# A change to a kernel

A Trainium2 kernel in raw Bass. Each change is traced through the code before it is run; then its result is given, and at the end why.

## The inputs

From the reference program:

~~~python
kernel_name = 'mk_adj_resnorm_d2_adj_r2_282e44'
~~~

The reference program's inputs, by name, type and shape:

~~~text
x: float32 [8, 1024, 128]
adj: float32 [1024, 1024]
L0_gnn_W1: float32 [128, 256]
L0_gnn_W2: float32 [256, 512]
L0_gnn_W3: float32 [512, 128]
L1_gnn_Wg0: float32 [128, 128]
L1_gnn_bg0: float32 [128]
L1_gnn_Wg1: float32 [128, 128]
L1_gnn_bg1: float32 [128]
L1_gnn_Wih: float32 [4, 512, 128]
L1_gnn_Whh: float32 [4, 512, 128]
L1_gnn_bih: float32 [4, 512]
L1_gnn_bhh: float32 [4, 512]
~~~

## The kernel

This version passes the check below. Parts that the changes do not touch are left out, as marked.

~~~python
from collections import namedtuple
from contextlib import ExitStack
import numpy as np
import concourse.bass as bass
import concourse.mybir as mybir
F32 = mybir.dt.float32
F32R = mybir.dt.float32r
I32 = mybir.dt.int32
ALU = mybir.AluOpType
ACT = mybir.ActivationFunctionType
P = 128
BANK = 512
BANKS = 8
HI, LO = 0, 1
# ... lines 15 to 21 left out
OPEN_BLOCK = PER_BLOCK * RUN
def node_order(n):
    return np.arange(n).reshape(n // BLOCKS, BLOCKS).T.reshape(n)
def build(nc, x, adj_t, w1, w2, w3, wg0, bg0, wg1, bg1, wih_t, whh_t, bih, bhh, xn, out):
    B, N, F = x.shape[0], P * x.shape[2], x.shape[3]
    H1, H2 = w1.shape[1], w2.shape[1]
    MT = N // P
    QUARTER = MT // 2
    HALVES = N // BANK
    K2, K3 = H1 // P, H2 // P
    PAIRS = B // 2
# ... lines 33 to 35 left out
    with ctx:
# ... lines 37 to 42 left out
        def sb(name, shape, dt, at=None):
# ... lines 44 to 47 left out
        adj = sb("adj", [P, 2, MT, N], F32R, adj_at)
        node_at = place(8 * KB)
        node = sb("node", [P, 2, N], F32R, node_at)
        node_raw = sb("node_raw", [P, N], F32, node_at + 4 * N)
        big_at = place(32 * KB)
        t7 = sb("t7", [P, 7, 2, BANK], F32R, big_at)
        t7_raw = sb("t7_raw", [P, 7, 2, BANK], F32, big_at)
        h2 = sb("h2", [P, 2, 2, K3, BANK], F32R, big_at)
        node_b = sb("node_b", [P, 2, N], F32R, big_at)
        adj_raw = sb("adj_raw", [P, MT, N], F32, big_at)
# ... lines 58 to 66 left out
        w0_raw = sb("w0_raw", [P, H1 + K2 * H2 + K3 * F], F32, r2_at)
# ... lines 68 to 70 left out
        s3t = sb("s3t", [P, 2, N], F32, s3t_at)
        s3_diff = sb("s3_diff", [P, QUARTER, BANK], F32, s3t_at)
# ... lines 73 to 76 left out
        w2s = sb("w2s", [P, 2, K2, H2], F32R, w0_at + 8 * H1)
        w3s = sb("w3s", [P, K3, 2, F], F32R, w0_at + 8 * (H1 + K2 * H2))
        sx_at = place(48 * KB)
        sx = sb("sx", [P, 3, 2, QUARTER, BANK], F32R, sx_at)
        sx_raw = sb("sx_raw", [P, 3, 2, QUARTER, BANK], F32, sx_at)
# ... lines 82 to 84 left out
        xb = sb("xb", [P, B, MT, F], F32, xb_at)
# ... lines 86 to 139 left out
        xb_in = sem("xb_in")
        block_sum = sem("block_sum")
        x_diff = sem("x_diff")
        adj_in = [sem(f"adj_in{m}") for m in range(MT)]
        w1_in = sem("w1_in")
        w0_in = sem("w0_in")
# ... lines 146 to 151 left out
        sq_done = sem("sq_done")
        sq_act = sem("sq_act")
        adj_used = sem("adj_used")
        a_mm, a_hi, a_lo = sem("a_mm"), sem("a_hi"), sem("a_lo")
        a_ln = sem("a_ln")
        b_mm, b_hi, b_lo = sem("b_mm"), sem("b_hi"), sem("b_lo")
        acc_step = sem("acc_step")
        acc_hi, acc_lo = sem("acc_hi"), sem("acc_lo")
        sum_mm, sum_hi, sum_lo = sem("sum_mm"), sem("sum_hi"), sem("sum_lo")
# ... lines 161 to 173 left out
        open_set = sem("open_set")
        out_early, out_done = sem("out_early"), sem("out_done")
        out_part = [sem("out_part0"), sem("out_part1"), sem("out_part2")]
        rows_done = [sem("rows_done0"), sem("rows_done1")]
        A3 = MT // 2
# ... lines 179 to 194 stand in the diff
                   + w1_names(1, 0, 2) + ["0 s3 1"] + w1_names(1, 2, 4)
# ... lines 196 to 222 stand in the diff
        LO_ONE = (["1 T1 sum", "1 B11", "0 s3t 1", "1 T2 sum", "1 T1", "1 T4 sum", "1 T2", "1 T3 sum", "1 B22", "1 q",
                   "1 T3", "1 B21", "1 T4", "1 r"] + lo_second(1, *LO_C) + ["s3 0 0", "s3 1 0", "1 s3t 1", "s3 0 1", "s3 1 1"])
# ... lines 225 to 233 stand in the diff
                           "0 T3", "0 B21", "0 T4", "0 r"]
        LO_NEXT = LO_START + lo_second(0, *LO_C) + LO_TAIL
        LO_LAST = LO_START + lo_second(0, *LO_C) + LO_ONE + ["n x"]
        TABLES = {"mm": (MM_FIRST, MM_NEXT, MM_NEXT), "hi": (HI_FIRST, HI_NEXT, HI_LAST),
# ... lines 238 to 241 left out
        def begun_at(kind, it):
            first, following, _ = TABLES[kind]
# ... lines 244 to 253 left out
        def total_of(kind):
            return begun_at(kind, PAIRS - 1) + len(TABLES[kind][2])
# ... lines 256 to 280 left out
        def bank(name):
            return ps[:, BANK_OF[name], :]
        def c_block(e, name, part):
            n = {"C11": (0, 0), "C12": (1, 0), "C21": (0, 1), "C22": (1, 1)}[name]
            cols = slice(n[1] * BANK, (n[1] + 1) * BANK)
            if e == "x":
                if part == "raw":
# ... lines 288 to 293 stand in the diff
        B_MM = 8
        GB = 6
        def splits(slot):
            return slot < B - 1
        def units_of(slot):
# ... lines 299 to 426 left out
        def ahead(what, slot, turn, more=0):
# ... lines 428 to 459 left out
        def high_count(slot, k):
            first = slot
# ... lines 462 to 509 left out
        def f32(ap):
            return ap.bitcast(F32)
        block = ctx.enter_context(nc.Block())
        @block.sync
        def _(sp):
# ... lines 515 to 532 left out
            def load_pair(of):
                src = x[2 * of:2 * of + 2] if isinstance(of, int) else x[bass.ds(of * 2, 2)]
                sp.dma_start(xp[:], src.rearrange("b p t c -> p b t c")).then_inc(xp_in, 16)
            def store_pair(of):
                dst = xn[2 * of:2 * of + 2] if isinstance(of, int) else xn[bass.ds(of * 2, 2)]
# ... lines 538 to 551 left out
            sp.wait_ge(xn_out, 16 * (PAIRS - 1))
            load_pair(PAIRS - 1)
            sp.wait_ge(a_mm, reached("mm", PAIRS - 1, "1 P4"))
            for b in range(B - 2):
                sp.dma_start(xb[:, b], xn[b]).then_inc(xb_in, 16)
            sp.dma_start(lw_raw[:, 0:SKIPS, :], wih_t.rearrange("s f g -> f s g")).then_inc(lw_in, 16)
            sp.dma_start(lw_raw[:, SKIPS:, :], whh_t[1:].rearrange("s f g -> f s g")).then_inc(lw_in, 16)
            sp.wait_ge(a_mm, reached("mm", PAIRS - 1, "1 s3 1"))
            for m in range(MT):
                sp.dma_start(adj_raw[:, m, :], adj_t[m * P:(m + 1) * P, :]).then_inc(adj_in[m], 16)
            with sp.Fori(0, OUT_BEFORE_LATE) as b:
                sp.wait_ge(out_ready, b + 2)
                sp.dma_start(out[bass.ds(b, 1)].rearrange("b p t c -> p (b t) c"),
                             xb[:, bass.ds(b, 1)].rearrange("p b t c -> p (b t) c")).then_inc(out_early, 16)
            for b in range(OUT_BEFORE_LATE, B - 1):
# ... lines 567 to 570 left out
                sp.dma_start(out[b], xb[:, b]).then_inc(out_done, 16)
            for v, (t0, t1) in enumerate(LAST_PARTS):
                sp.wait_ge(out_part[v], 1)
                sp.dma_start(out[B - 1][:, t0:t1, :],
                             xb[:, B - 1, t0:t1, :]).then_inc(out_done, 16)
            sp.wait_ge(out_early, 16 * OUT_BEFORE_LATE)
            sp.wait_ge(out_done, 16 * (B - 1 + len(LAST_PARTS) - OUT_BEFORE_LATE))
        @block.gpsimd
        def _(pool):
# ... lines 580 to 583 left out
            def a11(t):
                return square_half(t, 0)
            def a21(t):
                return square_half(t, 1)
            def a12(t):
# ... lines 589 to 604 stand in the diff
                                        ALU.subtract).then_inc(block_sum, 1)
            def x_diffs(it):
                def raw(v):
                    return t7_raw[:, v, LO, :]
                pool.wait_ge(xp_in, it * 32 + 16)
                pool.wait_ge(a_mm, reached("mm", it, "1 s3 1"))
                nc.gpsimd.tensor_tensor(raw(T1), x_block("B12"), x_block("B11"), ALU.subtract).then_inc(x_diff, 1)
                pool.wait_ge(x_diff, it * len(X_DIFFS) + 1)
                nc.gpsimd.tensor_tensor(raw(T2), x_block("B22"), raw(T1), ALU.subtract).then_inc(x_diff, 1)
                nc.gpsimd.tensor_tensor(raw(T3), x_block("B12"), x_block("B22"), ALU.subtract).then_inc(x_diff, 1)
                pool.wait_ge(x_diff, it * len(X_DIFFS) + 2)
                nc.gpsimd.tensor_tensor(raw(T4), x_block("B21"), raw(T2), ALU.subtract).then_inc(x_diff, 1)
# ... lines 617 to 620 left out
            for slot in range(back, SLOTS):
# ... lines 622 to 628 left out
                of, to = h_in(slot, back), runs_in(slot, back)
# ... lines 630 to 633 left out
        def _(pe):
            def product(dst, stat, mov, start, stop):
                pe.matmul(dst, stat(HI), mov(HI), start=start, stop=False)
                pe.matmul(dst, stat(HI), mov(LO), start=False, stop=False)
                return pe.matmul(dst, stat(LO), mov(HI), start=False, stop=stop)
# ... lines 639 to 650 left out
            def block_product(dst, v, start):
                for t in range(QUARTER):
                    tile = slice(t * P, (t + 1) * P)
                    for a, b in ((HI, HI), (HI, LO), (LO, HI)):
                        last = pe.matmul(dst, t7[:, B_BLOCK[v], a, tile], A_BLOCK[v](b, t),
                                         start=start and t == 0 and (a, b) == (HI, HI),
                                         stop=t == QUARTER - 1 and a == LO, skip_group_check=True)
                return last
            def first_tiles():
# ... lines 660 to 664 left out
                def term(elem, m, half, a, b):
                    of, name = elem
# ... lines 667 to 669 left out
                def by_half(elem, m, half):
                    of, name = elem
# ... lines 672 to 731 left out
            def pair_products(it):
                first = isinstance(it, int) and it == 0
                mm_names, lo_names = table("mm", it), table("lo", it)
                n_mm, waited = [4 if first else 0], [-1]
                def signals(last, name):
                    assert mm_names[n_mm[0]] == name, name
                    n_mm[0] += 1
                    last.then_inc(a_mm, 1)
                def lo_done(*names):
                    n = max(lo_names.index(name) for name in names)
                    if n > waited[0]:
                        waited[0] = n
                        pe.wait_ge(a_lo, reached("lo", it, lo_names[n]))
                def hi_done(name):
                    pe.wait_ge(a_hi, reached("hi", it, name))
                def w1_product(e, u):
                    lo_done((("x C12", "x C22"), ("x C11", "x C21"))[e][u // 2])
                    of = y1 if e == 0 else node
                    for t in range(2):
                        nt = (2 * u + t) * P
# ... lines 752 to 784 stand in the diff
                    lo_done(*((f"{e} C11", f"{e} C12") if half == 0 else (f"{e} C21", f"{e} C22")))
                    cols = slice(half * BANK, (half + 1) * BANK)
                    for k in range(K2):
                        last = product(bank(f"{e} h2 {half} {g}"), lambda i: w2s[:, i, k, g * P:(g + 1) * P],
# ... lines 789 to 803 left out
                def a3_tile(m, u, t):
                    nt = (2 * u + t) * P
                    dst = bank(f"a3 {u}")[:, 2 * t * F:(2 * t + 2) * F]
# ... lines 807 to 817 left out
                else:
                    pe.wait_ge(a_lo, reached_before("lo", it, "n T4"))
# ... lines 820 to 826 left out
                    signals(block_product(bank("x a"), 2, False), "x P2")
                    w1_product(0, 0)
                    w1_product(0, 1)
                    lo_done("x C22 sum")
# ... lines 831 to 837 stand in the diff
                h2_product(0, 1, 1)
                s3_product(0, 0)
                h2_product(0, 1, 2)
                h2_product(0, 1, 3)
# ... lines 842 to 1070 left out
        def _(act):
            def x_hi(batch, done):
                src = xb[:, batch:batch + 1] if isinstance(batch, int) else xb[:, bass.ds(batch, 1)]
                nc.scalar.activation(node[:, HI, :], src.rearrange("p b t c -> p (b t c)"),
                                     ACT.Copy).then_inc(done, 1)
            squares = [0]
            def square_here(m, cols):
                act.wait_ge(adj_in[m], 16)
                nc.scalar.activation(cols(m), cols(m), ACT.Square).then_inc(sq_act, 1)
                squares[0] += 1
                act.wait_ge(sq_act, squares[0])
            def adj_hi(m, cols):
# ... lines 1083 to 1088 stand in the diff
            act.wait_ge(sq_done, 1)
            adj_hi(0, left)
            act.wait_ge(x_in[0], 16)
            x_part_hi(node[:, HI, 0:X_FIRST * P], xp[:, 0, first])
            adj_hi(0, right)
# ... lines 1094 to 1098 left out
            act.wait_ge(sq_done, 2)
# ... lines 1100 to 1102 left out
            act.wait_ge(sq_done, 3)
# ... lines 1104 to 1107 left out
            act.wait_ge(sq_done, 4)
# ... lines 1109 to 1111 left out
            act.wait_ge(sq_done, 5)
            adj_hi(5, whole)
            square_here(6, whole)
            adj_hi(6, whole)
            act.wait_ge(w1_in, 16)
# ... lines 1117 to 1127 stand in the diff
                def hi_of(name, dst, src, func):
                    assert names[n_hi[0]] == name, name
                    n_hi[0] += 1
                    nc.scalar.activation(dst, src, func).then_inc(a_hi, 1)
                def mm_done(name):
                    act.wait_ge(a_mm, reached("mm", it, name))
                def lo_done(name):
# ... lines 1135 to 1144 stand in the diff
                        act.wait_ge(a_hi, reached("hi", it, f"{e} raw " + ("1" if v == B11 else "3")))
                    hi_of(f"{e} {name}", t7[:, v, HI, :], t7_raw[:, v, LO, :], ACT.Copy)
                def sum_hi(e, name):
                    lo_done(f"{e} {name} sum")
                    block_hi(e, name)
                def part_p1(e):
# ... lines 1151 to 1157 stand in the diff
                        lo_done(f"{e} {name} sum")
                        hi_of(f"{e} {name}", c_block(e, name, HI), c_block(e, name, "raw"), ACT.Copy)
                def h2_hi(e, half, g0, g1):
                    for g in range(g0, g1):
                        mm_done(f"{e} h2 {half} {g}")
                        hi_of(f"{e} h2 {half} {g}", h2[:, half, HI, g, :], bank(f"{e} h2 {half} {g}"), ACT.Relu)
                def turned_hi(e, half):
                    mm_done(f"turn {e} {half}")
                    hi_of(f"s3 {e} {half}", s3[:, HI, 4 * half:4 * half + 4, e, :],
                          bank(f"turn {e} {half}").rearrange("p (t c) -> p t c", t=4), ACT.Copy)
# ... lines 1168 to 1206 stand in the diff
                    c_hi("x", "C22")
                    c_hi("x", "C11")
                    raw(0, 0)
                    raw(0, 1)
# ... lines 1211 to 1217 left out
                    part_p1(0)
                    sum_hi(0, "T4")
                    sum_hi(0, "T3")
                    block_hi(0, "B21")
                    c_hi(0, "C12")
# ... lines 1223 to 1230 stand in the diff
                sum_hi(1, "T1")
                raw(1, 2)
                raw(1, 3)
                sum_hi(1, "T2")
                block_hi(1, "B22")
# ... lines 1236 to 1249 left out
                if not last_pair:
                    act.wait_ge(xp_in, it * 32 + 16)
                    mm_done("1 s3 1")
                    x_hi_of("B11")
                    x_hi_of("B22")
                    x_hi_of("B21")
# ... lines 1256 to 1279 stand in the diff
                def hi_part(name, half, dst, func):
                    act.wait_ge(b_mm, ahead("mm", slot, turn, unit_at(slot, name, half) + 1))
                    nc.scalar.activation(dst, ps[:, bank_of(slot, name, half), :], func).then_inc(b_hi, 1)
                k, gate, begun, n_ended, n_shift = 0, 0, [], 0, 0
                for item in items(slot):
# ... lines 1285 to 1306 left out
                    if item[0] == "weights":
                        act.wait_ge(lw_in, 16 * 8)
                        act.wait_ge(b_lo, MT)
                        for i in range(LW):
                            nc.scalar.activation(lw[:, HI, i, :], lw_raw[:, i, :], ACT.Copy).then_inc(lw_hi, 1)
# ... lines 1312 to 1331 left out
                    elif item[0] == "shift":
# ... lines 1333 to 1336 left out
                        for t in range(*item[1:3]):
                            rows = xb[:, b:b + 1, t, :] if isinstance(b, int) else xb[:, bass.ds(b, 1), t, :]
                            rows = rows.rearrange("p b c -> p (b c)")
# ... lines 1340 to 1344 left out
        def _(dve):
            def lo_part(dst, src, hi, done):
                nc.vector.tensor_tensor(dst, src, f32(hi), ALU.subtract).then_inc(done, 1)
            def lo_relu(dst, src, hi, done):
                nc.vector.scalar_tensor_tensor(out=dst, in0=src, scalar=0.0, in1=f32(hi), op0=ALU.max,
                                               op1=ALU.subtract).then_inc(done, 1)
            def pick(b, n):
                return slice(b, b + n) if isinstance(b, int) else bass.ds(b, n)
            def x_lo(batch, done):
                src = xb[:, batch:batch + 1] if isinstance(batch, int) else xb[:, bass.ds(batch, 1)]
# ... lines 1355 to 1404 left out
            def square_part(landed, m, cols):
                dve.wait_ge(landed, 16)
                nc.vector.tensor_tensor(cols(m), cols(m), cols(m), ALU.mult).then_inc(sq_done, 1)
# ... lines 1408 to 1411 left out
            left, right, whole = left_of, right_of, square_tile
            tail = slice(X_FIRST * P, N)
            nc.vector.memset(f32(sx[:, S1, HI, 0, :]), 1.0).then_inc(warm_set, 1)
            nc.vector.memset(took_wait[:, 0:1], 0.0).then_inc(out_ready, 1)
            square_part(adj_in[0], 0, left)
            dve.wait_ge(a_hi, prepared("adj0 left"))
            adj_lo(0, left)
            dve.wait_ge(a_hi, prepared("x0 first"))
            x_part_lo(node[:, LO, 0:X_FIRST * P], xp[:, 0, 0:X_FIRST], node[:, HI, 0:X_FIRST * P])
            dve.wait_ge(a_hi, prepared("adj0 right"))
            adj_lo(0, right)
            dve.wait_ge(a_hi, prepared("x1 first"))
            x_part_lo(node_b[:, LO, 0:X_FIRST * P], xp[:, 1, 0:X_FIRST], node_b[:, HI, 0:X_FIRST * P])
            dve.wait_ge(a_hi, prepared("x0 rest"))
            x_part_lo(node[:, LO, tail], xp[:, 0, X_FIRST:], node[:, HI, tail])
            for m in range(1, HALVED):
                square_part(adj_in[m], m, right)
                dve.wait_ge(a_hi, prepared(f"adj{m} left"))
                adj_lo(m, left)
                dve.wait_ge(a_hi, prepared(f"adj{m} right"))
                adj_lo(m, right)
                if m == 2:
                    dve.wait_ge(a_hi, prepared("x1 rest"))
                    x_part_lo(node_b[:, LO, tail], xp[:, 1, X_FIRST:], node_b[:, HI, tail])
            square_part(adj_in[5], 5, whole)
            for m in (4, 5):
                dve.wait_ge(a_hi, prepared(f"adj{m}"))
                adj_lo(m, whole)
            square_part(adj_in[7], 7, whole)
            dve.wait_ge(a_hi, prepared("adj6"))
            adj_lo(6, whole)
            dve.wait_ge(a_hi, prepared("w1"))
# ... lines 1444 to 1454 stand in the diff
                def counted(name):
                    assert names[n_lo[0]] == name, name
                    n_lo[0] += 1
                def hi_done(name):
                    dve.wait_ge(a_hi, reached("hi", it, name))
                def mm_done(name):
                    dve.wait_ge(a_mm, reached("mm", it, name))
                def own_done(name):
                    dve.wait_ge(a_lo, reached("lo", it, name))
# ... lines 1464 to 1466 left out
                def block_sum_of(e, name, in0, in1):
                    counted(f"{e} {name} sum")
                    nc.vector.tensor_tensor(raw_of(name), in0, in1, ALU.subtract).then_inc(a_lo, 1)
                def t1_sum(e):
                    hi_done(f"{e} raw 1")
                    block_sum_of(e, "T1", raw_of("T3"), raw_of("B11"))
                def t2_sum(e):
                    hi_done(f"{e} raw 3")
                    own_done(f"{e} T1 sum")
                    block_sum_of(e, "T2", raw_of("B22"), raw_of("T1"))
                def t3_sum(e):
                    block_sum_of(e, "T3", raw_of("T3"), raw_of("B22"))
                def t4_sum(e):
                    own_done(f"{e} T2 sum")
                    block_sum_of(e, "T4", raw_of("B21"), raw_of("T2"))
                def block_lo(e, name):
                    hi_done(f"{e} {name}")
                    counted(f"{e} {name}")
                    lo_part(t7[:, BLOCK[name], LO, :], raw_of(name), t7[:, BLOCK[name], HI, :], a_lo)
                def q_sum(e):
                    mm_done(f"{e} P5")
                    hi_done(f"{e} p1")
                    counted(f"{e} q")
                    nc.vector.tensor_tensor(c_block(e, "C22", "raw"), bank(f"{e} e"), c_block(e, "C21", "raw"),
                                            ALU.add).then_inc(a_lo, 1)
                def r_sum(e):
                    mm_done(f"{e} P6")
                    own_done(f"{e} q")
                    counted(f"{e} r")
                    nc.vector.tensor_tensor(c_block(e, "C12", "raw"), bank(f"{e} b"), c_block(e, "C22", "raw"),
                                            ALU.add).then_inc(a_lo, 1)
                def c_sum(e, name):
# ... lines 1499 to 1502 left out
                    nc.vector.tensor_tensor(c_block(e, name, "raw"), bank(f"{e} " + ("c" if name == "C12" else "b")),
                                            c_block(e, name, "raw"), ALU.add).then_inc(a_lo, 1)
                def c_lo(e, name):
                    hi_done(f"{e} {name}")
                    counted(f"{e} {name}")
                    lo_part(c_block(e, name, LO), bank(f"{e} a") if name == "C11" else c_block(e, name, "raw"),
                            c_block(e, name, HI), a_lo)
                def h2_lo(e, half, g0, g1):
                    for g in range(g0, g1):
                        hi_done(f"{e} h2 {half} {g}")
                        counted(f"{e} h2 {half} {g}")
                        lo_relu(h2[:, half, LO, g, :], bank(f"{e} h2 {half} {g}"), h2[:, half, HI, g, :], a_lo)
                def s3t_copy(e, half):
                    mm_done(f"{e} s3 {half}")
                    counted(f"{e} s3t {half}")
                    nc.vector.tensor_copy(s3t[:, e, half * BANK:(half + 1) * BANK], bank(f"{e} s3 {half}")).then_inc(a_lo, 1)
                def turned_lo(e, half):
                    hi_done(f"s3 {e} {half}")
                    counted(f"s3 {e} {half}")
                    lo_part(s3[:, LO, 4 * half:4 * half + 4, e, :],
                            bank(f"turn {e} {half}").rearrange("p (t c) -> p t c", t=4),
                            s3[:, HI, 4 * half:4 * half + 4, e, :], a_lo)
                def x_lo_of(name):
# ... lines 1526 to 1570 stand in the diff
                    q_sum("x")
                    row_aggregates(pair_rows(), stats_at(it - 1))
                    r_sum("x")
                    inverse_root(pair_rows(), stats_at(it - 1))
# ... lines 1575 to 1593 left out
                    r_sum(0)
                    scale_rows(pair_rows(), stats_at(it - 1), a_ln)
                def outputs(e):
                    c_sum(e, "C12")
# ... lines 1598 to 1612 stand in the diff
                t2_sum(1)
                block_lo(1, "T1")
                t4_sum(1)
                block_lo(1, "T2")
# ... lines 1617 to 1645 left out
            def pair_sums(it, own_at, counted):
# ... lines 1647 to 1649 left out
                last_pair = isinstance(it, int) and it == PAIRS - 1
# ... lines 1651 to 1706 left out
            def dve_slot(slot, turn):
# ... lines 1708 to 1714 left out
                for item in items(slot):
                    if isinstance(item, Step) or item == ("end",):
# ... lines 1717 to 1742 left out
                        for v in ended:
# ... lines 1744 to 1754 left out
                            if kept and v.p < 3 and v.s == v.p - 1:
                                h, tanh = (part.rearrange("q (b u) -> q b u", b=2) for part in (h, tanh))
                                rows = rows_by_node(v, slot)
# ... lines 1758 to 1762 left out
                            if v.s < v.p - 1:
                                to = hstep_in(v.stream)[:, :, span(v)]
                                hi, lo = to[:, HI], to[:, LO]
                            elif v.p == 1:
                                if v.w0 == 0 and 0 < slot - v.back < B - 1:
                                    dve.wait_ge(runs_set, batch_of(slot, turn, v.back))
                                to = h_in(slot, v.back)[:, :, v.w0:v.w0 + v.n]
                                if kept:
                                    to = to.rearrange("q i (b u) -> q i b u", b=2)
# ... lines 1772 to 1875 left out
def kernel(x, adj, L0_gnn_W1, L0_gnn_W2, L0_gnn_W3, L1_gnn_Wg0, L1_gnn_bg0, L1_gnn_Wg1, L1_gnn_bg1,
# ... lines 1877 to 1884 left out
    order = node_order(n)
# ... lines 1886 to 1899 left out
    xn = nc.dram_tensor("xn", (b - 2, P, n // P, f), F32, kind="Internal").ap()
# ... lines 1901 to 1903 left out
~~~

## The check

Each version is built for the chip and then run in the instruction-level simulator with its race detector on. The run must end, and the outputs must be finite and agree with the reference within bounds. A version can fail by a data race, a semaphore race, a deadlock, NaN or inf, wrong values, a read of memory that it has not written, or a refusal by the build. The simulator fills memory that was never written with NaN and refuses most reads of bytes that still belong to an earlier tile. The race detector takes semaphore waits and drains, with what follows from them, as order. Queue order serves between TensorE's matmuls and transposes, except in the row-tile case below; on another engine it does not order a compute instruction's write after an earlier compute instruction's read, whatever the distance. It also counts as data races, when nothing orders them, two engines on one PSUM bank and 32-partition quadrant, reads included; two matmuls from different row tiles of one tiling mode into one bank and quadrant; and two Pool instructions in which different Q7 cores both read or both write the same 16 partitions, the cores being counted from each operand's start partition. A wait on an engine's compute instruction covers its earlier compute instructions. Most reads of SBUF or PSUM bytes last written under another tensor's name are refused, padding included.

## Change 1, to the kernel above

~~~diff
--- before.py
+++ after.py
@@ -179,16 +179,15 @@
         B11, T1, T3, B21, B22, T2, T4 = range(7)
         S1, S4, S2 = range(3)
         PRE = ["adj0 left", "x0 first", "adj0 right", "x1 first", "x0 rest", "adj1 left", "adj1 right",
-               "adj2 left", "adj2 right", "x1 rest", "adj3 left", "adj3 right", "adj4", "adj5", "adj6", "w1", "adj7",
-               "w2 w3"]
+               "adj2 left", "adj2 right", "x1 rest", "adj3 left", "adj3 right", "adj4", "adj5", "adj6", "w1", "adj7"]
         X_FIRST, HALVED = 2, 4
         def prepared(name):
             return PRE.index(name) + 1
         def h2_names(e, half, g0, g1):
             return [f"{e} h2 {half} {g}" for g in range(g0, g1)]
-        ORDER, FIRST_ORDER = (1, 5, 6, 3, 7, 2, 4), (1, 5, 2, 6, 3, 7, 4)
-        def seven(e, order=ORDER):
-            return [f"{e} P{v}" for v in order]
+        ORDER = (1, 5, 6, 3, 7, 2, 4)
+        def seven(e):
+            return [f"{e} P{v}" for v in ORDER]
         def w1_names(e, u0, u1):
             return [f"{e} w1 {u}" for u in range(u0, u1)]
         MM_TAIL = (h2_names(0, 0, 0, K3) + h2_names(0, 1, 0, 2) + ["0 s3 0"] + h2_names(0, 1, 2, K3)
@@ -196,27 +195,28 @@
                    + seven(1) + h2_names(1, 0, 0, K3) + h2_names(1, 1, 0, 2) + ["1 s3 0"] + h2_names(1, 1, 2, K3)
                    + ["turn 0 0", "turn 1 0", "1 s3 1", "turn 0 1", "turn 1 1", "a3 first"]
                    + [f"a3 {u}" for u in range(A3)])
-        MM_FIRST = ["x0 0", "x0 1", "x1 0", "x1 1"] + w1_names(0, 0, 4) + seven(0, FIRST_ORDER) + MM_TAIL
+        PLAIN = ["0 C11", "0 C12", "0 C21", "0 C22"]
+        MM_FIRST = ["x0 0", "x0 1", "x1 0", "x1 1"] + w1_names(0, 0, 4) + PLAIN + MM_TAIL
         MM_NEXT = (["x P1", "x P5", "x P6", "x P3", "x P7", "x P2"] + w1_names(0, 0, 2) + ["x P4"]
                    + w1_names(0, 2, 4) + seven(0) + MM_TAIL)
         def c_names(e, *names):
             return [f"{e} {name}" for name in names]
         def hi_second(e, *names):
             return c_names(e, *names) + h2_names(e, 0, 0, K3) + h2_names(e, 1, 0, K3)
-        C_ORDER, C_FIRST = ("C12", "C22", "C11", "C21"), ("C11", "C12", "C22", "C21")
+        C_ORDER = ("C12", "C22", "C11", "C21")
+        X_H1 = ["x C12", "x C22", "0 h1 0", "0 h1 1", "x C11", "x C21", "0 h1 2", "0 h1 3", "w2 w3", "S1"] + PLAIN
         HI_ONE = (["1 raw 0", "1 raw 1", "1 B11", "1 T1", "1 raw 2", "1 raw 3", "1 T2", "1 B22", "1 p1", "1 T4",
                    "1 T3", "1 B21"] + hi_second(1, *C_ORDER) + ["s3 0 0", "s3 1 0", "s3 0 1", "s3 1 1"])
         HI_X = ["n B11", "n B22", "n B21", "n T1", "n T2", "n T3", "n T4"]
         FROM_A11 = ["from a11 0", "from a11 1"]
         HI_TAIL = HI_ONE + HI_X + FROM_A11
-        HI_FIRST = (PRE + ["x C12", "x C22", "S1", "0 raw 0", "0 raw 1", "0 B11", "0 T1", "x C11", "x C21", "0 raw 2",
-                           "0 raw 3", "0 B21", "0 T2", "S2", "0 p1", "0 B22", "S4", "0 T3", "S3", "0 T4"]
-                    + hi_second(0, *C_FIRST) + HI_TAIL)
+        HI_FIRST = (PRE + X_H1 + ["S2"] + h2_names(0, 0, 0, K3) + ["S3"] + h2_names(0, 1, 0, 2) + ["S4"]
+                    + h2_names(0, 1, 2, K3) + HI_TAIL)
         HI_START = ["x p1", "x C12", "x C22", "x C11", "0 raw 0", "0 raw 1", "0 B11", "0 T1", "0 raw 2", "0 raw 3",
                     "x C21", "0 T2", "0 B22", "0 p1", "0 T4", "0 T3", "0 B21"]
         HI_NEXT = HI_START + hi_second(0, *C_ORDER) + HI_TAIL
-        HI_LAST = HI_START + hi_second(0, *C_ORDER) + HI_ONE + FROM_A11 + ["n x"]
-        LO_C, LO_C_FIRST = ("C12 sum", "C12", "C22 sum", "C22", "C11", "C21 sum", "C21"), ("C12 sum", "C12", "C22 sum", "C22", "C21 sum", "C21")
+        HI_LAST = HI_START + hi_second(0, *C_ORDER) + HI_ONE + ["n x"] + FROM_A11
+        LO_C = ("C12 sum", "C12", "C22 sum", "C22", "C11", "C21 sum", "C21")
         def lo_second(e, *names):
             return (c_names(e, *names)
                     + h2_names(e, 0, 0, K3) + h2_names(e, 1, 0, 2) + [f"{e} s3t 0"] + h2_names(e, 1, 2, K3))
@@ -225,9 +225,8 @@
         LO_X = ["n B11", "n B22", "n B21", "n T1", "n T2", "n T3", "n T4"]
         X_DIFFS = ("T1", "T2", "T3", "T4")
         LO_TAIL = LO_ONE + LO_X
-        LO_FIRST = (PRE + ["S3 sum", "x C12", "x C22", "0 T1 sum", "0 B11", "S1", "0 T2 sum", "0 T1", "x C11", "x C21",
-                           "0 T4 sum", "0 B21", "0 T2", "S2", "0 q", "0 T3 sum", "0 B22", "S4", "0 T3", "S3", "0 T4",
-                           "0 C11", "0 r"] + lo_second(0, *LO_C_FIRST) + LO_TAIL)
+        LO_FIRST = (PRE + X_H1 + ["S2"] + h2_names(0, 0, 0, K3) + ["S3"] + h2_names(0, 1, 0, 2) + ["0 s3t 0", "S4"]
+                    + h2_names(0, 1, 2, K3) + LO_TAIL)
         SUMS = ["sum a11 2", "sum a11 3", "sum 0", "sum 1", "sum 2", "sum 3"]
         LO_START = SUMS + ["x q", "x r", "x C12 sum", "x C12", "x C22 sum", "x C22", "x C11", "0 T1 sum", "0 B11",
                            "x C21 sum", "0 T2 sum", "0 T1", "0 T4 sum", "0 T2", "0 T3 sum", "0 B22", "x C21", "0 q",
@@ -288,6 +287,11 @@
                     return (node_raw, y1_raw)[n[0]][:, cols]
                 return (node, y1)[n[0]][:, part, cols]
             return y2_raw[:, n[0], cols] if part == "raw" else y2[:, part, n[0], cols]
+        PLAIN_AT = {"C11": "a", "C12": "b", "C21": "e", "C22": "c"}
+        def h1_part(of, part, u):
+            one, other = ((B11, T3), (B21, B22))[u // 2]
+            return bass.AP(tensor=of, offset=(2 * one + part) * BANK + u % 2 * 2 * P,
+                           ap=[[7 * 2 * BANK, P], [P, 2], [2 * (other - one) * BANK, 2], [1, P]])
         LW = 2 * SKIPS - 1
         B_PRE = MT
         ADDED = 7
@@ -589,16 +593,15 @@
                 return square_half(QUARTER + t, 0)
             def a22(t):
                 return square_half(QUARTER + t, 1)
+            pool.wait_ge(a_lo, prepared("adj7"))
             for t in range(QUARTER):
-                pool.wait_ge(*((sq_act, 5), (sq_done, 5), (sq_act, 6), (sq_done, 6))[t])
-                if t == 0:
-                    pool.wait_ge(sq_done, 1)
                 nc.gpsimd.tensor_tensor(sx_raw[:, S1, LO, t, :], a21(t), a22(t), ALU.add).then_inc(block_sum, 1)
             for t in range(QUARTER):
-                pool.wait_ge(a_lo, prepared(f"adj{QUARTER + t}"))
                 pool.wait_ge(block_sum, t + 1)
                 nc.gpsimd.tensor_tensor(sx_raw[:, S2, LO, t, :], sx_raw[:, S1, LO, t, :], a11(t),
                                         ALU.subtract).then_inc(block_sum, 1)
+            for t in range(QUARTER):
+                nc.gpsimd.tensor_tensor(s3_diff[:, t, :], a21(t), a11(t), ALU.subtract).then_inc(block_sum, 1)
             for t in range(QUARTER):
                 pool.wait_ge(block_sum, QUARTER + t + 1)
                 nc.gpsimd.tensor_tensor(sx_raw[:, S4, LO, t, :], a12(t), sx_raw[:, S2, LO, t, :],
@@ -752,33 +755,37 @@
                         last = product(bank(f"{e} w1 {u}")[:, t * H1:(t + 1) * H1],
                                        lambda i: of[:, i, nt:nt + P], lambda i: w1s[:, i, :], True, True)
                     signals(last, f"{e} w1 {u}")
+                def plain_part(k, rows, half):
+                    of, dst = ((B11, T3), (B21, B22))[rows][k], bank("0 " + (("a", "e"), ("b", "c"))[k][half])
+                    for t in range(QUARTER):
+                        lo_done(f"0 h1 {2 * rows + t // 2}")
+                        last = product(dst, lambda i: t7[:, of, i, t * P:(t + 1) * P],
+                                       lambda i: adj[:, i, rows * QUARTER + t, half * BANK:(half + 1) * BANK],
+                                       (rows, t) == (0, 0), (rows, t) == (1, QUARTER - 1))
+                    return last
+                def plain_adjacency():
+                    for k in range(K2):
+                        if k == 1:
+                            lo_done("x C11", "x C21")
+                        for half in range(HALVES):
+                            plain_part(k, 0, half)
+                    for half in range(HALVES):
+                        for k in range(K2):
+                            signals(plain_part(k, 1, half), f"0 C{half + 1}{k + 1}")
                 def adjacency(e):
-                    at_first = first and e == 0
-                    def p2():
-                        lo_done(f"{e} B21")
-                        hi_done(f"{e} p1")
-                        signals(block_product(bank(f"{e} a"), 2, False), f"{e} P2")
                     lo_done(f"{e} B11")
                     signals(block_product(bank(f"{e} a"), 1, True), f"{e} P1")
                     lo_done(f"{e} T1")
-                    if at_first:
-                        lo_done("S1")
                     signals(block_product(bank(f"{e} e"), 5, True), f"{e} P5")
-                    if at_first:
-                        p2()
-                        lo_done("S2")
                     lo_done(f"{e} T2")
                     signals(block_product(bank(f"{e} b"), 6, True), f"{e} P6")
                     lo_done(f"{e} B22")
-                    if at_first:
-                        lo_done("S4")
                     signals(block_product(bank(f"{e} c"), 3, True), f"{e} P3")
                     lo_done(f"{e} r", f"{e} T3")
-                    if at_first:
-                        lo_done("S3")
                     signals(block_product(bank(f"{e} b"), 7, False), f"{e} P7")
-                    if not at_first:
-                        p2()
+                    lo_done(f"{e} B21")
+                    hi_done(f"{e} p1")
+                    signals(block_product(bank(f"{e} a"), 2, False), f"{e} P2")
                     lo_done(f"{e} T4", f"{e} C22 sum")
                     signals(block_product(bank(f"{e} b"), 4, False), f"{e} P4")
                 def h2_product(e, half, g):
@@ -831,7 +838,10 @@
                     signals(block_product(bank("x b"), 4, False), "x P4")
                     w1_product(0, 2)
                     w1_product(0, 3)
-                adjacency(0)
+                if first:
+                    plain_adjacency()
+                else:
+                    adjacency(0)
                 for g in range(K3):
                     h2_product(0, 0, g)
                 h2_product(0, 1, 0)
@@ -1083,6 +1093,13 @@
                 nc.scalar.activation(adj_part(HI, m, cols), cols(m), ACT.Copy).then_inc(a_hi, 1)
             def x_part_hi(dst, src):
                 nc.scalar.activation(dst, src.rearrange("p t c -> p (t c)"), ACT.Copy).then_inc(a_hi, 1)
+            def tile_hi(m):
+                act.wait_ge(adj_in[m], 32)
+                if m < MT - 1:
+                    act.wait_ge(adj_used, (PAIRS - 1) * (MT - 1) + (m + 1))
+                else:
+                    act.wait_ge(a_mm, total_of("mm"))
+                nc.scalar.activation(adj[:, HI, m, :], adj_raw[:, m, :], ACT.Copy).then_inc(b_hi, 1)
             first, rest = slice(0, X_FIRST), slice(X_FIRST, MT)
             left, right, whole = left_of, right_of, square_tile
             square_here(0, right)
@@ -1117,11 +1134,6 @@
             nc.scalar.activation(w1s[:, HI, :], w0_raw[:, 0:H1], ACT.Copy).then_inc(a_hi, 1)
             act.wait_ge(sq_done, 6)
             adj_hi(7, whole)
-            act.wait_ge(w0_in, 32)
-            nc.scalar.activation(w2s[:, HI, :, :].rearrange("p k g -> p (k g)"), w0_raw[:, H1:H1 + K2 * H2],
-                                 ACT.Copy)
-            nc.scalar.activation(w3s[:, :, HI, :], w0_raw[:, H1 + K2 * H2:].rearrange("p (k g) -> p k g", k=K3),
-                                 ACT.Copy).then_inc(a_hi, 1)
             def pair(it):
                 first, last_pair = (isinstance(it, int) and it == 0), (isinstance(it, int) and it == PAIRS - 1)
                 names, n_hi = table("hi", it), [len(PRE) if first else 0]
@@ -1135,10 +1147,7 @@
                     act.wait_ge(a_lo, reached("lo", it, name))
                 def raw(e, u):
                     mm_done(f"{e} w1 {u}")
-                    one, other = ((B11, T3), (B21, B22))[u // 2]
-                    to = bass.AP(tensor=t7_raw, offset=(2 * one + LO) * BANK + u % 2 * 2 * P,
-                                 ap=[[7 * 2 * BANK, P], [P, 2], [2 * (other - one) * BANK, 2], [1, P]])
-                    hi_of(f"{e} raw {u}", to, bank(f"{e} w1 {u}").rearrange("p (t k c) -> p t k c", t=2, k=2), ACT.Relu)
+                    hi_of(f"{e} raw {u}", h1_part(t7_raw, LO, u), bank(f"{e} w1 {u}").rearrange("p (t k c) -> p t k c", t=2, k=2), ACT.Relu)
                 def block_hi(e, name):
                     v = {"B11": B11, "T1": T1, "T2": T2, "B22": B22, "T3": T3, "B21": B21, "T4": T4}[name]
                     if v in (B11, B21, B22):
@@ -1151,7 +1160,10 @@
                     mm_done(f"{e} P1")
                     hi_of(f"{e} p1", c_block(e, "C21", "raw"), bank(f"{e} a"), ACT.Copy)
                 def c_hi(e, name):
-                    if name == "C11":
+                    if first and e == 0:
+                        mm_done(f"0 {name}")
+                        hi_of(f"0 {name}", c_block(0, name, HI), bank("0 " + PLAIN_AT[name]), ACT.Copy)
+                    elif name == "C11":
                         mm_done(f"{e} P2")
                         hi_of(f"{e} C11", c_block(e, "C11", HI), bank(f"{e} a"), ACT.Copy)
                     else:
@@ -1168,39 +1180,42 @@
                 def x_hi_of(name):
                     v = {"B11": B11, "B22": B22, "B21": B21}[name]
                     hi_of(f"n {name}", t7[:, v, HI, :], x_block(name), ACT.Copy)
+                def h1_hi(u):
+                    mm_done(f"0 w1 {u}")
+                    hi_of(f"0 h1 {u}", h1_part(t7, HI, u),
+                          bank(f"0 w1 {u}").rearrange("p (t k c) -> p t k c", t=2, k=2), ACT.Relu)
                 def adj_block_hi(name):
-                    v = {"S1": S1, "S2": S2, "S4": S4}[name]
-                    act.wait_ge(block_sum, {"S1": 1, "S2": 2, "S4": 3}[name] * QUARTER)
-                    if name == "S2":
-                        lo_done("S3 sum")
+                    v, sums = {"S1": (S1, 1), "S2": (S2, 3), "S4": (S4, 4)}[name]
+                    act.wait_ge(block_sum, sums * QUARTER)
                     hi_of(name, sx[:, v, HI, :, :], sx_raw[:, v, LO, :, :], ACT.Copy)
                 if first:
                     for name, unit in (("x C12", "x0 0"), ("x C22", "x0 1")):
                         mm_done(unit)
                         hi_of(name, c_block("x", name[2:], HI), bank(unit), ACT.Copy)
-                    adj_block_hi("S1")
-                    raw(0, 0)
-                    raw(0, 1)
-                    block_hi(0, "B11")
-                    sum_hi(0, "T1")
+                    h1_hi(0)
+                    h1_hi(1)
                     for name, unit in (("x C11", "x1 0"), ("x C21", "x1 1")):
                         mm_done(unit)
                         hi_of(name, c_block("x", name[2:], HI), bank(unit), ACT.Copy)
-                    raw(0, 2)
-                    raw(0, 3)
-                    block_hi(0, "B21")
-                    sum_hi(0, "T2")
-                    adj_block_hi("S2")
-                    part_p1(0)
-                    block_hi(0, "B22")
-                    adj_block_hi("S4")
-                    sum_hi(0, "T3")
-                    hi_of("S3", adj[:, HI, 0:QUARTER, BANK:N], s3_diff[:], ACT.Copy)
-                    sum_hi(0, "T4")
+                    h1_hi(2)
+                    h1_hi(3)
+                    act.wait_ge(w0_in, 32)
+                    nc.scalar.activation(w2s[:, HI, :, :].rearrange("p k g -> p (k g)"),
+                                         w0_raw[:, H1:H1 + K2 * H2], ACT.Copy)
+                    hi_of("w2 w3", w3s[:, :, HI, :], w0_raw[:, H1 + K2 * H2:].rearrange("p (k g) -> p k g", k=K3),
+                          ACT.Copy)
+                    adj_block_hi("S1")
                     c_hi(0, "C11")
                     c_hi(0, "C12")
+                    c_hi(0, "C21")
                     c_hi(0, "C22")
-                    c_hi(0, "C21")
+                    adj_block_hi("S2")
+                    h2_hi(0, 0, 0, K3)
+                    mm_done("0 C21")
+                    hi_of("S3", adj[:, HI, 0:QUARTER, BANK:N], s3_diff[:], ACT.Copy)
+                    h2_hi(0, 1, 0, 2)
+                    adj_block_hi("S4")
+                    h2_hi(0, 1, 2, K3)
                 else:
                     part_p1("x")
                     c_hi("x", "C12")
@@ -1223,8 +1238,8 @@
                     c_hi(0, "C22")
                     c_hi(0, "C11")
                     c_hi(0, "C21")
-                h2_hi(0, 0, 0, K3)
-                h2_hi(0, 1, 0, K3)
+                    h2_hi(0, 0, 0, K3)
+                    h2_hi(0, 1, 0, K3)
                 raw(1, 0)
                 raw(1, 1)
                 block_hi(1, "B11")
@@ -1256,24 +1271,21 @@
                     for v, name in enumerate(X_DIFFS):
                         act.wait_ge(x_diff, it * len(X_DIFFS) + (v + 1))
                         block_hi("n", name)
+                if last_pair:
+                    act.wait_ge(xb_in, 16 * (B - 2))
+                    hi_of("n x", node[:, HI, :], xb[:, 0].rearrange("p t c -> p (t c)"), ACT.Copy)
+                    tile_hi(0)
+                    tile_hi(1)
                 for u in range(2):
                     mm_done("a3 first")
                     hi_of(f"from a11 {u}", from_a11[:, u, :], bank(f"a3 {u}"), ACT.Copy)
-                if last_pair:
-                    act.wait_ge(xb_in, 16 * (B - 2))
-                    hi_of("n x", node[:, HI, :], xb[:, 0].rearrange("p t c -> p (t c)"), ACT.Copy)
                 assert n_hi[0] == len(names)
             pair(0)
             with act.Fori(1, PAIRS - 1) as it:
                 pair(it)
             pair(PAIRS - 1)
-            for m in range(MT):
-                act.wait_ge(adj_in[m], 32)
-                if m < MT - 1:
-                    act.wait_ge(adj_used, (PAIRS - 1) * (MT - 1) + (m + 1))
-                else:
-                    act.wait_ge(a_mm, total_of("mm"))
-                nc.scalar.activation(adj[:, HI, m, :], adj_raw[:, m, :], ACT.Copy).then_inc(b_hi, 1)
+            for m in range(2, MT):
+                tile_hi(m)
             act.wait_ge(acc_step, ADDED - 1)
             nc.scalar.activation(h0[:, HI, :], tile_sum[:], ACT.Copy).then_inc(acc_hi, 1)
             def act_slot(slot, turn):
@@ -1444,11 +1456,6 @@
             lo_part(w1s[:, LO, :], w0_raw[:, 0:H1], w1s[:, HI, :], a_lo)
             dve.wait_ge(a_hi, prepared("adj7"))
             adj_lo(7, whole)
-            dve.wait_ge(a_hi, prepared("w2 w3"))
-            nc.vector.tensor_tensor(w2s[:, LO, :, :].rearrange("p k g -> p (k g)"), w0_raw[:, H1:H1 + K2 * H2],
-                                    f32(w2s[:, HI, :, :]).rearrange("p k g -> p (k g)"), ALU.subtract)
-            lo_part(w3s[:, :, LO, :], w0_raw[:, H1 + K2 * H2:].rearrange("p (k g) -> p k g", k=K3),
-                    w3s[:, :, HI, :], a_lo)
             def pair(it):
                 first, last_pair = (isinstance(it, int) and it == 0), (isinstance(it, int) and it == PAIRS - 1)
                 names, n_lo = table("lo", it), [len(PRE) if first else 0]
@@ -1526,45 +1533,54 @@
                     hi_done(f"n {name}")
                     counted(f"n {name}")
                     lo_part(t7[:, BLOCK[name], LO, :], x_block(name), t7[:, BLOCK[name], HI, :], a_lo)
+                def h1_lo(u):
+                    hi_done(f"0 h1 {u}")
+                    counted(f"0 h1 {u}")
+                    lo_relu(h1_part(t7, LO, u), bank(f"0 w1 {u}").rearrange("p (t k c) -> p t k c", t=2, k=2),
+                            h1_part(t7, HI, u), a_lo)
                 def adj_block_lo(name):
                     v = {"S1": S1, "S2": S2, "S4": S4}[name]
                     hi_done(name)
-                    if name != "S4":
-                        dve.wait_ge(block_sum, {"S1": 2, "S2": 3}[name] * QUARTER)
+                    dve.wait_ge(block_sum, {"S1": 2, "S2": 4, "S4": 4}[name] * QUARTER)
                     counted(name)
                     lo_part(sx[:, v, LO, :, :], sx_raw[:, v, LO, :, :], sx[:, v, HI, :, :], a_lo)
+                def plain_lo(name):
+                    hi_done(f"0 {name}")
+                    counted(f"0 {name}")
+                    lo_part(c_block(0, name, LO), bank("0 " + PLAIN_AT[name]), c_block(0, name, HI), a_lo)
                 if first:
-                    counted("S3 sum")
-                    nc.vector.tensor_tensor(s3_diff[:], sx_raw[:, S2, HI, :, :], sx_raw[:, S4, HI, :, :],
-                                            ALU.subtract).then_inc(a_lo, 1)
                     for name, unit in (("C12", "x0 0"), ("C22", "x0 1")):
                         hi_done(f"x {name}")
                         counted(f"x {name}")
                         lo_part(c_block("x", name, LO), bank(unit), c_block("x", name, HI), a_lo)
-                    t1_sum(0)
-                    block_lo(0, "B11")
-                    adj_block_lo("S1")
-                    t2_sum(0)
-                    block_lo(0, "T1")
+                    h1_lo(0)
+                    h1_lo(1)
                     for name, unit in (("C11", "x1 0"), ("C21", "x1 1")):
                         hi_done(f"x {name}")
                         counted(f"x {name}")
                         lo_part(c_block("x", name, LO), bank(unit), c_block("x", name, HI), a_lo)
-                    t4_sum(0)
-                    block_lo(0, "B21")
-                    block_lo(0, "T2")
+                    h1_lo(2)
+                    h1_lo(3)
+                    hi_done("w2 w3")
+                    counted("w2 w3")
+                    nc.vector.tensor_tensor(w2s[:, LO, :, :].rearrange("p k g -> p (k g)"), w0_raw[:, H1:H1 + K2 * H2],
+                                            f32(w2s[:, HI, :, :]).rearrange("p k g -> p (k g)"), ALU.subtract)
+                    lo_part(w3s[:, :, LO, :], w0_raw[:, H1 + K2 * H2:].rearrange("p (k g) -> p k g", k=K3),
+                            w3s[:, :, HI, :], a_lo)
+                    adj_block_lo("S1")
+                    plain_lo("C11")
+                    plain_lo("C12")
+                    plain_lo("C21")
+                    plain_lo("C22")
                     adj_block_lo("S2")
-                    q_sum(0)
-                    t3_sum(0)
-                    block_lo(0, "B22")
-                    adj_block_lo("S4")
-                    block_lo(0, "T3")
+                    h2_lo(0, 0, 0, K3)
                     hi_done("S3")
                     counted("S3")
                     lo_part(adj[:, LO, 0:QUARTER, BANK:N], s3_diff[:], adj[:, HI, 0:QUARTER, BANK:N], a_lo)
-                    block_lo(0, "T4")
-                    c_lo(0, "C11")
-                    r_sum(0)
+                    h2_lo(0, 1, 0, 2)
+                    s3t_copy(0, 0)
+                    adj_block_lo("S4")
+                    h2_lo(0, 1, 2, K3)
                 else:
                     pair_sums(it - 1, lambda name: reached("lo", it, name), counted)
                     row_stats(pair_rows(), stats_at(it - 1))
@@ -1598,15 +1614,15 @@
                     c_lo(e, "C12")
                     c_sum(e, "C22")
                     c_lo(e, "C22")
-                    if not (first and e == 0):
-                        c_lo(e, "C11")
+                    c_lo(e, "C11")
                     c_sum(e, "C21")
                     c_lo(e, "C21")
                     h2_lo(e, 0, 0, K3)
                     h2_lo(e, 1, 0, 2)
                     s3t_copy(e, 0)
                     h2_lo(e, 1, 2, K3)
-                outputs(0)
+                if not first:
+                    outputs(0)
                 t1_sum(1)
                 block_lo(1, "B11")
                 s3t_copy(0, 1)
~~~

### Trace

1. Diff, in order.
   - Tables: "w2 w3" leaves `PRE` (17 names remain). The first pair's seven products become `PLAIN`. `HI_FIRST` and `LO_FIRST` are rewritten, and `HI_LAST` puts "n x" before `FROM_A11`.
   - `PLAIN_AT` and `h1_part` are new: banks a, b, e, c and the t7 blocks B11, T3, B21, B22.
   - Pool: one wait on `a_lo`, and `s3_diff` is now made on Pool, third of four groups on `block_sum`.
   - PE: `plain_part` and `plain_adjacency` are added; `adjacency` loses its first-pair branches.
   - ACT: `tile_hi`, `h1_hi`, a new `c_hi` branch, w2/w3 moved into the first pair, and tiles 0 and 1 converted early in the last pair.
   - DVE: `h1_lo`, `plain_lo`, w2/w3 moved, new S and h2 order, `outputs(0)` skipped for the first pair.

2. Do the counters agree with the tables? ACT emits x C12, x C22, h1 0, h1 1, x C11, x C21, h1 2, h1 3, w2 w3, S1, C11, C12, C21, C22, S2, four h2, S3, two h2, S4, two h2. That is `HI_FIRST`. DVE emits the same with "0 s3t 0" before S4, as in `LO_FIRST`. PE signals C11, C12, C21, C22, as in `PLAIN`. In `HI_LAST`, n x precedes the two `from a11` names, as the code now does.

3. Is `h1_part` addressed correctly? For u=3, `one, other = B21, B22 = 3, 4`. The offset is (6+part)*512+256, the partition step is 7*2*512 = 7168 (one row), and the k step is 1024 elements (one block). Tile t adds 128. `plain_part` with rows=1, t=2..3 waits for `0 h1 3` and reads columns 256..511 of blocks 3 and 4. For rows=0, `other-one` = 2 reaches T3. Both t7 and t7_raw have this shape. Addressing holds.

4. Are the plain products the right blocks? Half 0, k 0 goes to bank a = C11; half 0, k 1 to b = C12; half 1, k 0 to e = C21; half 1, k 1 to c = C22. `c_block` takes n=(k, half), and `PLAIN_AT` agrees. Each bank gets `start` only at (0,0) and `stop` only at (1,3), with 8 node tiles of three terms. One open group per bank: the Trainium skill's PSUM page says a first matmul clears bits over its own bank only, so the four interleaved groups keep their sums, provided the names map to four banks.

5. Bank reuse. `w1_product` for e=0 waits for x C12 or x C22, since the tuple is indexed by e first. So `lo_done("x C11", "x C21")` at k==1 is a real wait. h1 0 follows x C22, so x0's banks are free for a and e. `BANK_OF` is left out. Whether b or c shares a bank with w1 2/3, or h2 0 shares one with e or c, cannot be read here.

6. Pool sums. `pool.wait_ge(a_lo, prepared("adj7"))` is 17, and DVE's first 17 increments are the prelude, so all squares and their splits have ended. Counts on `block_sum`: S1 4, S2 8, s3_diff 12, S4 16. The old S3 source was S2 HI minus S4 HI, which matches a21 minus a11. ACT overwrites S2 HI at 12, after s3_diff has read it, and S4 HI at 16. DVE rewrites S1 LO at 8, after the S2 sums read it, and S2 LO at 16, after S4 read it. These close.

7. Is S3 written into adj too early? It covers tiles 0..3, columns 512..1023, read by `plain_part(k, 0, 1)`. Both such calls precede the first signal, and ACT waits for "0 C21". The s3_diff data (12) was already covered by ACT's S2 wait. DVE's S2 wait of 16 covers its own read.

8. h2 over t7. Both lie at `big_at`; `h2_hi` waits for h2 products that follow every plain product on PE, whose matmuls complete in order. The t7 readers on DVE (`h1_lo`) are covered by PE's wait for h1 3. Closed.

9. s3t over s3_diff: both are at `s3t_at`. `s3t[:, 0, 0:512]` is exactly the bytes of `s3_diff[:, 0, :]`. DVE reads all of s3_diff in the "S3" `lo_part`, then runs two `h2_lo`, then `s3t_copy(0, 0)` writes those bytes. Does a wait order that write after DVE's own read? Queue order on DVE does not serve for a write after a read. `s3t_copy` waits only `mm_done("0 s3 0")`.
   - Before "0 s3 0" PE waits for C21/C22 in `h2_product(0, 1, g)`, which precede S3 in `a_lo`.
   - s3 half 0 needs h2 half 0, whose last name "0 h2 0 3" stands one place before S3 in `LO_FIRST`. A wait for that value does not cover S3.
   - The two `h2_lo` wait on `a_hi`. ACT after S3 waits on `a_mm` and `block_sum`, not on `a_lo`, so nothing of DVE's S3 comes back that way. ACT's own read of s3_diff is covered, DVE's is not.
   The opening of `s3_product` is left out; only a wait there beyond its operands, on an index at or past S3, would close this. In the old table S3 preceded T4, which PE awaited before P4, long before s3 0. That cover went with the branch.

10. w2/w3. DVE's reads of `w0_raw` now come after h1 3. ACT's `c_hi(0, "C11")` writes y2 after mm C11, for which PE awaited only h1 3. If y2 shared `r2_at`, that would be another unordered pair; the layout is left out. The values themselves are ready: `h2_product` waits for lo C12, later than "w2 w3".

11. First-pair outputs. `h2_lo` for all groups and `s3t_copy(0, 0)` appear in the first branch, so skipping `outputs(0)` drops nothing. C21 and C22 lo precede h2 half 1.

12. Last pair. `tile_hi(0)` and `tile_hi(1)` wait for `adj_in` at 32 (DMAs issued after "1 s3 1") and `adj_used`. PE's increments are in left-out lines; if tiles 0 and 1 are released before `from a11` is needed, there is no cycle. `b_hi` keeps its order 0..7.

13. Weighing. Addresses, tables and sums hold. The unordered DVE read of s3_diff and DVE write of s3t in the first pair has no closing line in print, and would be reported on every schedule. Steps 5 and 10 hold further possible conflicts, also races. The forecast is a data race at `s3t_copy(0, 0)`, with doubt resting on the unseen waits of `s3_product`.

Verdict before the run: it fails with a data race (chance of passing: 36 in 100).

### Result

The version was refused by the build.

~~~text
AssertionError: scalar_tensor_tensor: in1 lowers to [[7168, 128], [128, 2], [2048, 2], [1, 128]], which has 3 free dimensions of more than one element; the compiler back end takes at most two besides the partition dimension (contiguous dimensions merge: slice or rearrange the operand so that they do, or issue one scalar_tensor_tensor per outer index) (the compiler back end: "ScalarTensorTensor instruction requires 2D or 3D inputs")
  line 1685, in _: pair(0)
  line 1556, in pair: h1_lo(0)
  line 1539, in h1_lo: lo_relu(h1_part(t7, LO, u), bank(f"0 w1 {u}").rearrange("p (t k c) -> p t k c", t=2, k=2),
  line 1361, in lo_relu: nc.vector.scalar_tensor_tensor(out=dst, in0=src, scalar=0.0, in1=f32(hi), op0=ALU.max,
~~~

## Trying a fix

The build refuses `in1` of the `scalar_tensor_tensor` in `lo_relu`, reached from `h1_lo(0)`. `h1_part` returns `[7168, 128]` for the partitions, then tile, block and column dimensions. At u=0, `other - one` is 2, so the block step is 2 * 2 * 512 = 2048; tiles step 128 and columns run 128. Tile rows do not join across blocks, so three free dimensions remain where two are allowed. The output has the same pattern. The added `h1_lo` sets this off; the old `raw` used it only as an ACT activation output. A repair needs two-dimensional operands, all of the block written, and still one `a_lo` increment per name. One instruction per tile supplies that and leaves the PSUM source contiguous. `lo_relu` itself stays, since its `h2_lo` operands are plain rows.

~~~diff
--- before.py
+++ after.py
@@ -1537,6 +1537,10 @@
                     hi_done(f"0 h1 {u}")
                     counted(f"0 h1 {u}")
-                    lo_relu(h1_part(t7, LO, u), bank(f"0 w1 {u}").rearrange("p (t k c) -> p t k c", t=2, k=2),
-                            h1_part(t7, HI, u), a_lo)
+                    src = bank(f"0 w1 {u}").rearrange("p (t k c) -> p t k c", t=2, k=2)
+                    for t in range(2):
+                        last = nc.vector.scalar_tensor_tensor(out=h1_part(t7, LO, u)[:, t, :, :], in0=src[:, t, :, :],
+                                                              scalar=0.0, in1=f32(h1_part(t7, HI, u)[:, t, :, :]),
+                                                              op0=ALU.max, op1=ALU.subtract)
+                    last.then_inc(a_lo, 1)
                 def adj_block_lo(name):
                     v = {"S1": S1, "S2": S2, "S4": S4}[name]
~~~

Each instruction now has a block dimension of 2 and a column dimension of 128, within the limit. Only the second increments `a_lo`, and a wait on it covers the first, so `LO_FIRST` keeps its count. The two halves write disjoint columns. The new risk is small: slicing a hand-built pattern. The larger one is what the refusal hid, above all step 9's `s3t_copy(0, 0)` over `s3_diff`, whose order may rest on a left-out wait. Chance of passing: 40 in 100.

The patched version failed with a data race.

~~~text
RaceCondition: Single-core race (core 0)
WRITE(y2_61) without proper synchronization with prior op READ(w0_raw_64) which is DVE instruction #38, but this WRITE is only synchronized with DVE instructions through #37.
Prior Instruction I-6876 : DVE TensorTensor wait:S[a_hi]>=26 out=[dt.float32r@w2s_72_set+1024:[[2048, 128], [1, 1024]]] in=[dt.float32@w0_raw_64_set+256:[[1792, 128], [1, 1024]], dt.float32@w2s_72_set:[[2048, 128], [1, 1024]]] op=AluOpType.subtract 
Current Instruction I-5219 : ACT Activation wait:S[a_mm]>=9 out=[dt.float32r@y2_61_set:[[4096, 128], [1, 512]]] in=[dt.float32@ps_set:[[4096, 128], [1, 512]], 0, 1, 0] func=ActivationFunctionType.Copy  update:S[a_hi]++1
~~~

### A second try, on top of the first

The first fault is gone; the build passes and a race it hid shows. ACT's `c_hi(0, "C11")` writes `y2`, 512 columns, after `a_mm` reaches 9: four x units, four w1 units, C11. DVE instruction #38 reads 1024 columns of `w0_raw` for `w2s` LO, and the two tensors overlap. PE awaited only `0 h1 3` before C11, so ACT knows DVE through #37. The change moved the weight split from the prelude to after `h1_lo(3)` and lost the order that later waits gave. ACT must wait for the `a_lo` count of "w2 w3", which covers both DVE reads and, through DVE's `a_hi` wait, ACT's own. Step 9's pair is the same slip: DVE reads `s3_diff` for S3 and `s3t_copy(0, 0)` rewrites it with no printed order, so DVE awaits its own S3 count.

~~~diff
--- before.py
+++ after.py
@@ -1206,4 +1206,5 @@
                           ACT.Copy)
                     adj_block_hi("S1")
+                    lo_done("w2 w3")
                     c_hi(0, "C11")
                     c_hi(0, "C12")
@@ -1583,4 +1584,5 @@
                     lo_part(adj[:, LO, 0:QUARTER, BANK:N], s3_diff[:], adj[:, HI, 0:QUARTER, BANK:N], a_lo)
                     h2_lo(0, 1, 0, 2)
+                    own_done("S3")
                     s3t_copy(0, 0)
                     adj_block_lo("S4")
~~~

Neither wait can block: ACT has already issued "w2 w3" on `a_hi`, which DVE needs, and DVE has already issued S3. No count changes. DVE's `plain_lo` writes follow ACT's C11, so they inherit the order. Left is what step 5 doubts: banks e and c are drained after C12, while `h2_product(0, 0, g)` awaits only C11 and C12. The last pair's early tiles also rest on unprinted lines. Chance of passing: 54 in 100.

The patched version passed the check.

The message shows that `w0_raw` and `y2` needed an order; the pass shows only that with both waits added the check reports nothing more. The patched version was not run on a chip. The two patches cure the refusal and the shown race and keep the change's work, at the price of making ACT await "w2 w3" before C11. `own_done("S3")` was tested only together with it and rests on left-out waits of `s3_product`, so its need is not proven. Step 5's bank doubt was not reported.

## Why change 1 failed

The refusal is decided by operand shape: after contiguous dimensions merge, `scalar_tensor_tensor` takes at most two free dimensions, a rule that the message gives. Before the change, DVE split these t7 blocks through `block_lo`, one whole block of contiguous elements at a time.

The race is decided by the check's rule that a write needs a wait, or what follows from one, that covers every earlier read of the bytes on another engine. While "w2 w3" stood in `PRE`, each later name on `a_lo`, such as "0 B11", which PE awaited before P1, covered the DVE reads of `w0_raw` before `y2` was written.

On a chip. The build refuses this version, so no program exists and nothing reaches a chip.

The trace in hindsight. Step 3 asked only whether `h1_part` addressed the right bytes and closed with "Addressing holds". It never asked which instruction takes the pattern. The printed `lo_relu` shows `scalar_tensor_tensor`, and merging the four printed dimensions by hand leaves three free ones. The limit itself is not in the printed kernel; the message gives it.

Step 10 named the second fault on a condition, that `y2` shares bytes with `w0_raw`, and the second run bore it out. It deserved more weight: the lost order was in print, and only the layout was missing.

Step 9's unordered pair on `s3_diff` and `s3t` was never reported; the patched version orders it with `own_done("S3")`, so no run shows whether it was open. Step 13's "on every schedule" was too strong while the waits of `s3_product` were unprinted, and it weighed only races, though a refusal comes before any race can be seen.

To carry over. When a change hands a strided helper pattern to a different instruction, here from `activation` to `scalar_tensor_tensor`, write out each operand's dimensions, merge the contiguous ones, and compare the free dimensions left with what that instruction takes. When it moves reads later, recheck which wait covers them before their bytes are rewritten.
